# A change to a kernel

A Trainium2 kernel in raw Bass. Each change is traced through the code before it is run; then its result is given, and at the end why.

## The inputs

From the reference program:

~~~python
kernel_name = 'mk_sandwich_d1_jaxref_r8_51b853'
_drawn_inputs = setup_inputs
def setup_inputs(seed: int=0):
    np.random.seed(seed)
    _w = jnp.asarray
    def _L0_attn_setup():
        import jax, jax.numpy as jnp
        import numpy as np
        import math
        D_MODEL = 128
        NUM_HEADS = 16
        D_HEAD = D_MODEL // NUM_HEADS
        BATCH = 4
        SEQ = 256
        def _trunc_normal(key, shape, sd):
            return sd * jax.random.truncated_normal(key, -3.0, 3.0, shape, dtype=jnp.float32)
        key = jax.random.key(seed)
        kx, kq, kk, kv, ko = jax.random.split(key, 5)
        sd = (2.0 / (NUM_HEADS * D_HEAD + D_MODEL)) ** 0.5
        x = jax.random.normal(kx, (BATCH, SEQ, D_MODEL), dtype=jnp.float32)
        WQ = _trunc_normal(kq, (NUM_HEADS, D_HEAD, D_MODEL), sd)
        WK = _trunc_normal(kk, (NUM_HEADS, D_HEAD, D_MODEL), sd)
        WV = _trunc_normal(kv, (NUM_HEADS, D_HEAD, D_MODEL), sd)
        WO = _trunc_normal(ko, (NUM_HEADS, D_MODEL, D_HEAD), sd)
        return {'x': x, 'WQ': WQ, 'WK': WK, 'WV': WV, 'WO': WO}
    _L0_attn_in = _L0_attn_setup()
    def _L0_ffn_setup():
        import jax, jax.numpy as jnp
        import numpy as np
        E, D, F = (8, 128, 512)
        B, S = (4, 256)
        def _layernorm(x, g, b, eps=1e-05):
            mu = jnp.mean(x, axis=-1, keepdims=True)
            var = jnp.var(x, axis=-1, keepdims=True)
            return (x - mu) * jax.lax.rsqrt(var + eps) * g + b
        key = jax.random.key(seed)
        ks = jax.random.split(key, 5)
        return {'input_features': jax.random.normal(ks[0], (B, S, D), jnp.float32), 'centroids': jax.random.normal(ks[1], (E, D), jnp.float32) * 0.1, 'ln_g': jnp.ones((E, D), jnp.float32), 'ln_b': jnp.zeros((E, D), jnp.float32), 'w1': jax.random.normal(ks[2], (E, F, D), jnp.float32) * (1.0 / np.sqrt(D).astype(np.float32)), 'b1': jnp.zeros((E, F), jnp.float32), 'w2': jax.random.normal(ks[3], (E, D, F), jnp.float32) * (1.0 / np.sqrt(F).astype(np.float32)), 'b2': jnp.zeros((E, D), jnp.float32)}
    _L0_ffn_in = _L0_ffn_setup()
    _d = {'L0_attn_x': _L0_attn_in['x'], 'L0_attn_WQ': _L0_attn_in['WQ'], 'L0_attn_WK': _L0_attn_in['WK'], 'L0_attn_WV': _L0_attn_in['WV'], 'L0_attn_WO': _L0_attn_in['WO'], 'L0_ffn_centroids': _L0_ffn_in['centroids'], 'L0_ffn_ln_g': _L0_ffn_in['ln_g'], 'L0_ffn_ln_b': _L0_ffn_in['ln_b'], 'L0_ffn_w1': _L0_ffn_in['w1'], 'L0_ffn_b1': _L0_ffn_in['b1'], 'L0_ffn_w2': _L0_ffn_in['w2'], 'L0_ffn_b2': _L0_ffn_in['b2']}
    _x0 = _d['L0_attn_x']
    _d['L0_attn_x'] = jax.random.normal(jax.random.fold_in(jax.random.key(seed), 1), (16, 256, 128), dtype=_x0.dtype)
    del _x0
    return _d
def setup_inputs(seed=0):
    import zlib
    import numpy as np
    out = dict(_drawn_inputs(seed))
    spreads = {'L0_ffn_ln_g': (1.0, 0.2),
     'L0_ffn_ln_b': (0.0, 0.368),
     'L0_ffn_b1': (0.0, 0.375),
     'L0_ffn_b2': (0.0, 0.271)}
    factors = {}
    for name, (base, spread) in spreads.items():
        noise = np.random.default_rng([zlib.crc32(name.encode()), seed]).standard_normal(out[name].shape)
        drawn = base * np.exp(spread * noise) if base else spread * noise
        out[name] = jnp.asarray(drawn.astype(out[name].dtype))
    for name, factor in factors.items():
        out[name] = (out[name] * factor).astype(out[name].dtype)
    return out
~~~

## The kernel

This version passes the check below. Parts that the changes do not touch are left out, as marked.

~~~python
from contextlib import ExitStack
import numpy as np
import concourse.bass as bass
from concourse import mybir
ALU = mybir.AluOpType
ACT = mybir.ActivationFunctionType
AX_X = mybir.AxisListType.X
F32 = mybir.dt.float32
BF16 = mybir.dt.bfloat16
I32 = mybir.dt.int32
U32 = mybir.dt.uint32
P = 128
EPS = 1e-5
NEG = -1e30
class Nth:
# ... lines 16 to 19 left out
    def times(self, a, b=0):
        return a * self.k + b
    def turns(self, ring, a, b=0):
        return a * (self.k // ring) + b
    def slot(self, ring):
        return self.k % ring
    def follows(self, n):
        return self.k >= n
    def pick(self, table, width=1, step=1, b=0):
        at = self.times(step, b)
        return table[:, at:at + width]
def sandwich_kernel(nc, x, attn_w, w1x, w2t, b2, cent_t, out):
    B, SEQ, D = x.shape
    NH = 16
    DH = D // NH
    E = w1x.shape[0]
    F = w2t.shape[1] // E
    NT = B * SEQ // P
    FC = F // P
    FX = F + 2 + FC
    assert w1x.shape[2] == FX
    NG = NH // 4
    SCALE = float(DH) ** -0.5
    ST = NT + E - 1
    TOK, GATE, EPSV, BIAS, RSTD, GAIN = range(D, D + 6)
    ROW = D + 6
    CAP = (NT + 1) * P
    BASE = P * P
    assert (E - 1) * (NT + 1) + NT - P <= 2 * P
    assert D == P and SEQ == 2 * P and B % 2 == 0
    RING = 3
    UB, XR, OR, WR, ZR = 3, 14, 4, 4, 4
# ... lines 52 to 56 left out
    with ExitStack() as ctx:
        def sb(name, shape, dt=F32):
            return ctx.enter_context(nc.sbuf_tensor(name, shape, dt))
        def ps(name, shape, dt=F32):
            return ctx.enter_context(nc.psum_tensor(name, shape, dt))
        def sem(name):
            return ctx.enter_context(nc.semaphore(name))
        wat = sb("wat", [P, 4, D])
        w1s = sb("w1s", [P, WR, FX])
        w2_tab = sb("w2_tab", [P, E * FC * D])
        b2_tab = sb("b2_tab", [P, E * D])
        cent = sb("cent", [P, E])
        ident = sb("ident", [P, P])
        identb = sb("identb", [P, P], BF16)
        causal = sb("causal", [P, 4, P], BF16)
        before = sb("before", [P, P])
        beforeb = sb("beforeb", [P, P], BF16)
        ones = sb("ones", [P, P])
        onesb = sb("onesb", [P, P], BF16)
        mhalf = sb("mhalf", [P, NT])
        x_all = sb("x_all", [P, NT, D])
        pay = sb("pay", [P, RING, 2, ROW])
# ... lines 79 to 85 left out
        xn = sb("xn", [P, RING, 2, D])
        xnT = sb("xnT", [P, RING, SEQ])
        qkp = sb("qkp", [P, RING, 6, SEQ], BF16)
        res1 = sb("res1", [P, 2, SEQ])
        aug = sb("aug", [P, 2 * RING * NH * SEQ], BF16)
        augv = aug[:, :].rearrange("p (s r h t) -> p s r h t", s=2, r=RING, h=NH)
        qaug, kaug = augv[:, 0], augv[:, 1]
        nmf = sb("nmf", [P, RING, NH, 2])
        nmp = sb("nmp", [P, RING, 2, 2, 16], BF16)
        nmT = sb("nmT", [32, RING, 2, P], BF16)
# ... lines 96 to 103 stand in the diff
        st_ln = sb("st_ln", [P, 2, 2, 6])
# ... lines 105 to 111 left out
        wo = sb("wo", [P, D])
        centc = sb("centc", [P, E])
        fT = sb("fT", [P, 2, P])
        aff = sb("aff", [P, NT, E])
# ... lines 116 to 125 left out
        run = sb("run", [P, NT + 1, E], BF16)
        run0 = sb("run0", [P, E])
        rank = sb("rank", [P, NT, E])
# ... lines 129 to 132 left out
        cnt = sb("cnt", [P, E])
        ends = sb("ends", [P, E], I32)
# ... lines 135 to 142 left out
        def carve(table, *shapes):
            flat = table[:].rearrange("p a b c d -> p (a b c d)" if len(table.shape) == 5 else
                                      "p a b c -> p (a b c)" if len(table.shape) == 4 else "p a b -> p (a b)")
            at, views = 0, []
# ... lines 147 to 157 left out
        nh, nT, hs, zb, zf, zn, zo = carve(vaug, (2, D), (2, P), (2, FC, P), (2, D), (ZR, D), (2, D), (OR, D))
# ... lines 159 to 162 left out
        nbz = sb("nbz", [P, ZR])
# ... lines 164 to 171 stand in the diff
                 "otr_r rden_d on_d onT_r onT_d y_r y_d "
                 "ln_st ln_ag ln_ve ln_rs x2_d fT_r wo_st wo_ag wo_d cm_r cm_d am_d fT_d ar_r ar_d id_in "
                 "ln_sh chosen ex_d al_p al_d run_d pw_d pf_d pos_d total_r tl ends_d rt pads "
                 "nh_d xsT_r nT_d h_r ha_d hd_d z_r zb_d zf_d st_z agg_z ve_z rs_z nb_z zn_d zo_d").split()
# ... lines 176 to 184 left out
        STATS = [(0, 2), (2, 2 * RING), (2 * RING, 4 * RING), (4 * RING, NT // 2 + 2 * RING), (NT // 2 + 2 * RING, NT)]
        block = ctx.enter_context(nc.Block())
# ... lines 187 to 192 stand in the diff
                return S[:, p, c * P:(c + 1) * P]
# ... lines 194 to 203 left out
        def column(t, n):
            return w1s[:, t.slot(WR), F + n:F + n + 1]
        def expert(eng, t):
            return eng.value_load(t.pick(eidx)[0:1], min_val=0, max_val=E - 1)
        def at(i, stage):
            b = i.plus(stage)
            return b if 0 <= b.k <= LAST else None
        def pad(eng, experts):
            for e in experts:
                end = eng.value_load(ends[0:1, e:e + 1], min_val=e * CAP, max_val=(e + 1) * CAP - P)
                eng.dma_start(xs_dram[bass.ds(end, P), :], fill[:, :]).then_inc(s["pads"], 16)
        @block.sync
        def _(sp):
            xv = x.rearrange("b (t p) d -> p (b t) d", p=P)
            sp.dma_start(x_all[:, 0:2, :], xv[:, 0:2, :]).then_inc(s["x_in"], 16)
            sp.dma_start(wat[:, :, :], attn_w.rearrange("k p n -> p k n")).then_inc(s["w_attn"], 16)
            sp.dma_start(x_all[:, 2:2 * RING, :], xv[:, 2:2 * RING, :]).then_inc(s["x_next"], 16)
            sp.dma_start(x_all[:, 2 * RING:NT, :], xv[:, 2 * RING:NT, :]).then_inc(s["x_rest"], 16)
# ... lines 222 to 227 left out
            def parts_in(b):
                p = b.slot(RING)
                sp.wait_ge(qk_w[p], b.turns(RING, 16, 16))
                if b.follows(RING):
                    sp.wait_ge(s["st1_r"], b.times(NG, -NG * (RING - 1)))
# ... lines 233 to 240 left out
            def shift(b, half):
                p = b.slot(RING)
                sp.wait_ge(s["sh_d"], b.times(2, half + 1))
                if b.follows(RING):
                    sp.wait_ge(s["st1_r"], b.times(NG, -NG * (RING - 1)))
                sp.dma_start(qaug[SHIFT:P, p, 8 * half:8 * half + 8].rearrange("c h (q t) -> c (h q) t", t=P),
                             nmT[:, p, half]).then_inc(sh_in[half], 16)
# ... lines 248 to 256 left out
            def step(i):
# ... lines 258 to 269 left out
                if i.k == 0:
                    sp.dma_start(cent[:, :], cent_t).then_inc(s["w_cent"], 16)
# ... lines 272 to 274 left out
            sp.wait_ge(s["ends_d"], 1)
# ... lines 276 to 284 left out
            def rows_in(t):
# ... lines 286 to 290 left out
                sp.dma_start(xs[:, q], xs_dram[bass.ds(row, P), :]).then_inc(xs_in[q], 16)
# ... lines 292 to 309 left out
        def _(pool):
# ... lines 311 to 325 left out
            def low(b):
# ... lines 327 to 330 left out
                g.tensor_tensor(part(p, 2), res1[:, :, :], part(p, 1), op=ALU.subtract).then_inc(s["parts_d"], 1)
            def select(i, gr):
                v = p0[:, gr % 2, :, 0:P]
                pool.wait_ge(s["exp0"], i.times(NG, gr + 1))
                g.affine_select(out=v, in_=v, compare_op=ALU.is_ge, fill=0.0, base=0,
                                pattern=[[0, 4], [1, P]], channel_multiplier=-1).then_inc(s["sel0"], 1)
                pool.wait_ge(s["exp1"], i.times(NG, gr + 1))
# ... lines 338 to 340 left out
            def power(b, n):
                pool.wait_ge(s["ln_ve"], b.times(2, n + 1))
                if n == 0:
                    ins = g.tensor_tensor(rs_y[:, :], ve_y[:, :], mhalf[:, 0:2], op=ALU.pow)
                else:
                    ins = g.tensor_tensor(pay[:, b.slot(RING), :, RSTD:RSTD + 2], ve_x2[:, :, :],
                                          mhalf[:, 0:4].rearrange("p (t n) -> p t n", n=2), op=ALU.pow)
                ins.then_inc(s["ln_rs"], 1)
            def number(b):
                pool.wait_ge(s["x2_d"], b.times(1, 1))
                g.tensor_copy(pay[:, b.slot(RING), :, TOK].bitcast(I32), b.pick(tokid, 2, 2)).then_inc(s["id_in"], 1)
            def scatter(b, t):
# ... lines 353 to 358 left out
                g.indirect_dma_start(out=xs_dram, out_offset=bass.IndirectOffsetOnAxis(ap=pos[:, p, t:t + 1].bitcast(U32), axis=0),
                                     in_=pay[:, p, t, :], in_offset=None).then_inc(scat[p], 16)
# ... lines 361 to 363 left out
            g.memset(ones[:, :], 1.0).then_inc(s["consts"], 1)
            g.tensor_copy(identb[:, :], ident[:, :]).then_inc(s["consts"], 1)
# ... lines 366 to 374 left out
            g.iota(tokid[:, :], [[P, NT]], base=0, channel_multiplier=1).then_inc(s["ids_r"], 1)
# ... lines 376 to 384 left out
            g.iota(fill[:, TOK:TOK + 1].bitcast(I32), [[0, 1]], base=NT * P, channel_multiplier=1).then_inc(s["ids_r"], 1)
# ... lines 386 to 390 left out
            def step(i):
                t, ln, last = at(i, 0), at(i, -2), at(i, -4)
# ... lines 393 to 434 left out
        def _(act):
            a = nc.scalar
            def xnT_out(b):
                p = b.slot(RING)
# ... lines 439 to 451 stand in the diff
                a.activation(part(p, 1), res1[:, :, :], ACT.Copy).then_inc(s["mid_d"], 1)
            def shift_out(b, half):
                act.wait_ge(s["shT_r"], b.times(2, half + 1))
# ... lines 455 to 461 stand in the diff
                if b.follows(RING):
# ... lines 463 to 470 stand in the diff
                    act.wait_ge(s["pv"], i.times(NG, gr - 1))
                a.activation(p0[:, gr % 2], ST0[:, :, :], ACT.Exp, scale=SCALE).then_inc(s["exp0"], 1)
            def exp_far(i, gr):
                act.wait_ge(s["st1_r"], i.times(NG, gr + 1))
                a.activation(p1[:, gr % 2], ST1[:, :, :], ACT.Exp, scale=SCALE).then_inc(s["exp1"], 1)
# ... lines 476 to 504 stand in the diff
                a.activation(i.pick(eneg, 2, 2), i.pick(amaxr, 2, 2), ACT.Exp, scale=-1.0).then_inc(s["ex_d"], 1)
            def normalise_x(b):
# ... lines 507 to 509 left out
                for t in (0, 1):
                    src = b.pick(x_all, 1, 2, t).rearrange("p o d -> p (o d)")
# ... lines 512 to 524 left out
            def step(i):
                t, new, nxt, old, l2, ln, last = (at(i, n) for n in (0, 3, 1, -1, -2, -3, -4))
# ... lines 527 to 529 left out
                    y_out(l2)
                if t:
                    exp_far(t, 0)
                    shift_out(t, 1)
                if new:
                    normalise_x(new)
                if old:
                    o_out(old, 1)
                if ln:
                    fT_out(ln)
                if t:
                    exp_near(t, 1)
# ... lines 542 to 546 left out
                if ln or last:
                    affinities_and_ranks_out(i.plus(-3), ln, last)
                if t:
                    exp_far(t, 2)
                if nxt:
                    shift_out(nxt, 0)
                if nxt:
                    v_out(nxt)
                if t:
                    o_out(t, 0)
                if t:
                    exp_near(t, 3)
                if old:
                    onT_out(old)
# ... lines 561 to 564 left out
                if ln:
# ... lines 566 to 569 left out
            act.wait_ge(s["ends_d"], 1)
            pad(act, range(1, E, 2))
            def normalise(t):
                q = t.slot(XR)
                act.wait_ge(xs_in[q], t.turns(XR, 16, 16))
                if t.follows(2):
                    act.wait_ge(s["xsT_r"], t.times(1, -1))
                a.activation(nh[:, t.slot(2)], xs[:, q, 0:D], ACT.Identity, scale=xs[:, q, GAIN:GAIN + 1],
                             bias=xs[:, q, BIAS:BIAS + 1]).then_inc(s["nh_d"], 1)
            def apply(t):
# ... lines 580 to 583 left out
                a.activation(zn[:, p], zf[:, z], ACT.Identity, scale=rsz[:, z:z + 1], bias=nbz[:, z:z + 1])\
                    .then_inc(s["zn_d"], 1)
            def enter(t):
                p = t.slot(2)
                act.wait_ge(w1_in[t.slot(WR)], t.turns(WR, 16, 16))
# ... lines 589 to 595 stand in the diff
                act.wait_ge(s["h_r"], t.times(2, 1))
                if t.follows(2):
                    act.wait_ge(s["z_r"], t.times(1, -1))
                for c in range(NA):
                    last = a.activation(hs[:, p, c], hidden(p, c), ACT.Relu, bias=column(t, 2 + c))
# ... lines 601 to 611 left out
            tiles(act, tile_step)
# ... lines 613 to 649 stand in the diff
                if n == 0:
# ... lines 651 to 669 left out
            def scores_near(i, gr):
# ... lines 671 to 673 left out
                if i.k > 0 or gr > 0:
                    pe.wait_ge(s["exp0"], i.times(NG, gr))
# ... lines 676 to 679 left out
            def scores_far(i, gr):
                p = i.slot(RING)
                if i.k > 0 or gr > 0:
                    pe.wait_ge(s["exp1"], i.times(NG, gr))
                for j in range(4):
                    h = 4 * gr + j
# ... lines 686 to 752 stand in the diff
                transpose_x(Nth(n))
# ... lines 754 to 765 left out
            def step(i):
                t, new, nxt, old, l2, ln, last = (at(i, n) for n in (0, 3, 1, -1, -2, -3, -4))
                for gr in range(NG):
# ... lines 769 to 771 left out
                        scores_by_query(nxt, gr, 0)
# ... lines 773 to 779 stand in the diff
                        affinities_and_ranks(i.plus(-3), ln, last)
                    if gr == 3 and old:
                        transpose_on(old)
# ... lines 783 to 788 left out
                    if gr == 0 and old:
                        weigh_values(old, 3)
                    if gr == 0 and ln:
# ... lines 792 to 799 stand in the diff
                        project_qk(new)
# ... lines 801 to 803 left out
                        transpose_x(new)
# ... lines 805 to 812 stand in the diff
            def enter(t):
                p = t.slot(2)
# ... lines 815 to 821 stand in the diff
                pe.wait_ge(s["nT_d"], t.times(1, 1))
                for c in range(FC):
                    if t.follows(2) and c in (0, NA):
                        pe.wait_ge(s["hd_d" if c else "ha_d"], t.times(1, -1))
                    last = mm(hidden(p, c), w1s[:, t.slot(WR), c * P:(c + 1) * P], nT[:, p], start=True, stop=True)
                    if c in (NA - 1, FC - 1):
                        last.then_inc(s["h_r"], 1)
            def down_(t):
# ... lines 830 to 832 left out
                if t.follows(2):
                    pe.wait_ge(s["zb_d"], t.times(1, -1))
# ... lines 835 to 841 stand in the diff
                if n := tile(t, 2):
# ... lines 843 to 848 left out
            tiles(pe, tile_step)
# ... lines 850 to 855 stand in the diff
                    lo, hi = lo + k, min(lo + k + 1, hi)
                for t in range(lo, hi):
                    ins = v.bn_stats(stx[:, t], x_all[:, t])
                    if t == STATS[n][1] - 1:
                        ins.then_inc(s["st_x"], 1)
# ... lines 861 to 872 left out
            def x_bias(n):
                lo, hi = STATS[n]
                dve.wait_ge(s["rs_x"], n + 1)
                v.scalar_tensor_tensor(out=nbx[:, lo:hi], in0=mvx[:, lo:hi, 0], scalar=-1.0, in1=rsx[:, lo:hi],
                                       op0=ALU.mult, op1=ALU.mult).then_inc(s["nb_x"], 1)
            def normalise_x(b):
                p = b.slot(RING)
                for t in (0, 1):
                    src = b.pick(x_all, 1, 2, t).rearrange("p o d -> p (o d)")
                    last = v.tensor_scalar(xn[:, p, t], src, b.pick(mvx, 1, 2, t)[:, :, 0], b.pick(rsx, 1, 2, t),
                                           ALU.subtract, ALU.mult)
                last.then_inc(s["xn_r"], 1)
            def residue(b):
# ... lines 886 to 892 stand in the diff
                n = 3 * gr + u
# ... lines 894 to 904 left out
            def shift_parts(b, half):
                p = b.slot(RING)
                src = nmf[:, p, 8 * half:8 * half + 8].rearrange("p h q -> p (h q)")
                dve.wait_ge(s["red"], b.times(12, 6 * half + 6))
                if b.follows(RING):
                    dve.wait_ge(s["shT_r"], b.times(2, half + 1 - 2 * RING))
# ... lines 911 to 925 stand in the diff
                if n == 1:
                    dve.wait_ge(s["wo_st"], 1)
                    v.bn_aggr(mv_wo[:, :], st_wo[:, :]).then_inc(s["wo_ag"], 1)
                if n == 2:
                    dve.wait_ge(s["wo_ag"], 1)
# ... lines 931 to 937 stand in the diff
                    return lambda t: yb[:, b.slot(RING), t]
                return lambda t: pay[:, b.slot(RING), t, 0:D]
            def moments(b, n):
                return mv_x2[:, b.slot(2)] if n else mv_y[:, :]
            def ln_stats(b, n):
                dve.wait_ge(s[("y_d", "x2_d")[n]], b.times(1, 1))
# ... lines 944 to 973 left out
            def choose(b, n):
                if n == 0:
                    dve.wait_ge(s["ar_d"], b.times(1, 1))
                    v.tensor_reduce(b.pick(amax, 2, 2), b.pick(aff, 2, 2), op=ALU.max, axis=AX_X).then_inc(s["chosen"], 1)
# ... lines 978 to 998 left out
            def scale_max(b):
                dve.wait_ge(s["chosen"], b.times(4, 1))
                dve.wait_ge(s["ln_rs"], b.times(2, 2))
                v.tensor_tensor(b.pick(amaxr, 2, 2), b.pick(amax, 2, 2), pay[:, b.slot(RING), :, RSTD],
                                ALU.mult).then_inc(s["am_d"], 1)
            def alphas(b, n):
# ... lines 1005 to 1009 left out
                else:
                    dve.wait_ge(s["al_p"], b.times(1, 1))
                    v.reciprocal(pay[:, b.slot(RING), :, GATE], b.pick(eneg, 2, 2)).then_inc(s["al_d"], 1)
            def ln_shift(b):
                row = pay[:, b.slot(RING)]
                dve.wait_ge(s["ln_rs"], b.times(2, 2))
                v.scalar_tensor_tensor(out=row[:, :, BIAS], in0=moments(b, 1)[:, :, 0], scalar=-1.0, in1=row[:, :, GAIN],
                                       op0=ALU.mult, op1=ALU.mult).then_inc(s["ln_sh"], 1)
            def place(b, n):
                if n == 0:
                    dve.wait_ge(s["ar_d"], b.times(1, 2))
                    v.tensor_tensor(b.pick(posw, 2, 2), b.pick(rank, 2, 2), b.pick(hot, 2, 2),
                                    ALU.mult).then_inc(s["pw_d"], 1)
                if n == 1:
                    dve.wait_ge(s["pw_d"], b.times(1, 1))
                    v.tensor_reduce(b.pick(posf, 2, 2), b.pick(posw, 2, 2), op=ALU.add, axis=AX_X).then_inc(s["pf_d"], 1)
                if n == 2:
                    dve.wait_ge(s["pf_d"], b.times(1, 1))
                    v.tensor_scalar(pos[:, b.slot(RING)], b.pick(posf, 2, 2), float(BASE), None, ALU.add).then_inc(s["pos_d"], 1)
            dve.wait_ge(s["rs_x"], 1)
            normalise_x(Nth(0))
            dve.wait_ge(s["x_next"], 16)
            x_stats(1)
# ... lines 1033 to 1039 stand in the diff
            v.memset(qaug[:, 1].bitcast(F32), 0.0).then_inc(s["qzero"], 1)
            v.memset(qaug[:, 2].bitcast(F32), 0.0).then_inc(s["qzero"], 1)
# ... lines 1042 to 1044 left out
            x_stats(2)
            x_variance(2)
# ... lines 1047 to 1054 stand in the diff
                if gr % 2:
                    shift_parts(Nth(0), gr // 2)
# ... lines 1057 to 1059 left out
            def step(i):
                new, nxt, old = at(i, 3), at(i, 1), at(i, -1)
# ... lines 1062 to 1071 left out
                    x_bias(i.k + 2)
                if l2:
# ... lines 1074 to 1081 stand in the diff
                    ln_variance(l2, 0)
# ... lines 1083 to 1089 stand in the diff
                    maxima_and_stats(i, nxt, 1, 2)
                if nxt:
# ... lines 1092 to 1143 left out
            def link(ins):
                chain[0] += 1
# ... lines 1146 to 1153 stand in the diff
            cur, n = 0, 1
            while n < E:
                v.tensor_copy(ntile[:, cur + 1, 0:n], ntile[:, cur, 0:n])
                link(v.tensor_tensor(ntile[:, cur + 1, n:E], ntile[:, cur, n:E], ntile[:, cur, 0:E - n], ALU.add))
# ... lines 1158 to 1167 left out
            v.tensor_scalar(rows_at[:, :], rowf[:, 1], float(E * CAP), None, ALU.min).then_inc(s["rt"], 1)
# ... lines 1169 to 1171 left out
            def relu(t):
# ... lines 1173 to 1177 left out
                for c in range(NA, FC):
                    last = v.tensor_scalar(hs[:, p, c], hidden(p, c), column(t, 2 + c), 0.0, ALU.add, ALU.max)
                last.then_inc(s["hd_d"], 1)
            def add_bias(t):
# ... lines 1182 to 1188 stand in the diff
                if t.follows(ZR):
                    dve.wait_ge(s["zn_d"], t.times(1, 1 - ZR))
                v.scalar_tensor_tensor(out=zf[:, z], in0=zb[:, p], scalar=xs[:, q, GATE:GATE + 1], in1=xs[:, q, 0:D],
                                       op0=ALU.mult, op1=ALU.add).then_inc(s["zf_d"], 1)
# ... lines 1193 to 1203 left out
            def z_bias(t):
                z = t.slot(ZR)
                dve.wait_ge(s["rs_z"], t.times(1, 1))
                v.scalar_tensor_tensor(out=nbz[:, z:z + 1], in0=mvz[:, z, 0:1], scalar=-1.0, in1=rsz[:, z:z + 1],
                                       op0=ALU.mult, op1=ALU.mult).then_inc(s["nb_z"], 1)
            def add_x(t):
# ... lines 1210 to 1213 left out
                v.tensor_tensor(zo[:, t.slot(OR)], zn[:, p], xs[:, q, 0:D], ALU.add).then_inc(s["zo_d"], 1)
# ... lines 1215 to 1233 left out
def kernel(L0_attn_x, L0_attn_WQ, L0_attn_WK, L0_attn_WV, L0_attn_WO, L0_ffn_centroids, L0_ffn_ln_g, L0_ffn_ln_b,
# ... lines 1235 to 1237 left out
    nh, dh, d = L0_attn_WQ.shape
# ... lines 1239 to 1245 stand in the diff
                          np.asarray(L0_ffn_b1).reshape(e, f // 128, 128).transpose(0, 2, 1)], axis=2)
    arrays = {"x": L0_attn_x, "attn_w": attn_w, "w1x": w1x, "w2t": w2t,
              "b2": L0_ffn_b2, "cent_t": np.asarray(L0_ffn_centroids).T}
    nc = bacc.Bacc("TRN2", target_bir_lowering=False, num_devices=1)
    ins, args = {}, {}
    for name, value in arrays.items():
        value = np.ascontiguousarray(value)
        ins[f"in_{name}"] = value
        args[name] = nc.dram_tensor(f"in_{name}", value.shape, mybir.dt.from_np(value.dtype), kind="ExternalInput").ap()
# ... lines 1255 to 1257 left out
~~~

## The check

Each version is built for the chip and then run in the instruction-level simulator with its race detector on. The run must end, and the outputs must be finite and agree with the reference within bounds. A version can fail by a data race, a semaphore race, a deadlock, NaN or inf, wrong values, a read of memory that it has not written, or a refusal by the build. The simulator fills memory that was never written with NaN and refuses most reads of bytes that still belong to an earlier tile.

## Change 1, to the kernel above

~~~diff
--- before.py
+++ after.py
@@ -96,8 +96,8 @@
         vaug = sb("vaug", [P, RING, 2, NH, 32])
         p0 = sb("p0", [P, 2, 4, SEQ])
         p1 = sb("p1", [P, 2, 4, P])
-        oT = sb("oT", [P, 4, SEQ])
-        rden = sb("rden", [P, 2, NH])
+        oT = sb("oT", [P, 2, SEQ])
+        rden = sb("rden", [P, 2 * NH])
         on = sb("on", [P, 2, NH, DH])
         onT = sb("onT", [P, SEQ])
         yb = sb("yb", [P, RING, 2, D])
@@ -164,8 +164,9 @@
         S = ps("S", [P, 2, 512])
         ST0 = ps("ST0", [P, 4, SEQ])
         ST1 = ps("ST1", [P, 4, P])
-        O = ps("O", [P, 2, 2, SEQ])
-        M = ps("M", [P, 512])
+        O = ps("O", [P, 2, SEQ])
+        MA = ps("MA", [P, 512])
+        MB = ps("MB", [P, 512])
         names = ("w_attn w_cent w_ffn x_in x_next x_rest qzero kone ids_r consts pmem vmem vones "
                  "st_x agg_x ve_x rs_x nb_x xn_r xnT_r xnT_d qk_r hi_d r1_d mid_d parts_d "
                  "v_r v_d s_r red nm_hi nm_d shT_r sh_d st0_r st1_r exp0 exp1 sel0 sel1 pv o_ev "
@@ -187,6 +188,8 @@
         LAST = B - 1
         def part(p, c):
             return qkp[:, p, c:6 - c:5 - 2 * c, :]
+        def vgroups(p):
+            return vaug[:, p].rearrange("p t (a o j) n -> p (t a) o j n", o=2, j=4)
         NA = FC // 2
         def hidden(p, c):
             if c < NA:
@@ -439,13 +442,13 @@
                 act.wait_ge(s["xnT_r"], b.times(1, 1))
                 if b.follows(RING):
                     act.wait_ge(s["v_r"], b.times(1, 1 - RING))
-                a.activation(xnT[:, p], M[:, 0:SEQ], ACT.Copy).then_inc(s["xnT_d"], 1)
+                a.activation(xnT[:, p], MA[:, 0:SEQ], ACT.Copy).then_inc(s["xnT_d"], 1)
             def high(b):
                 p = b.slot(RING)
                 act.wait_ge(s["qk_r"], b.times(1, 1))
                 if b.follows(RING):
                     act.wait_ge(qk_w[p], b.turns(RING, 16))
-                a.activation(part(p, 0), M[:, :].rearrange("p (s t) -> p s t", s=2), ACT.Copy).then_inc(s["hi_d"], 1)
+                a.activation(part(p, 0), MB[:, :].rearrange("p (s t) -> p s t", s=2), ACT.Copy).then_inc(s["hi_d"], 1)
             def middle(b):
                 p = b.slot(RING)
                 act.wait_ge(s["r1_d"], b.times(1, 1))
@@ -455,7 +458,7 @@
                 if b.follows(RING):
                     act.wait_ge(sh_in[half], b.times(16, 16 * (1 - RING)))
                 p = b.slot(RING)
-                a.activation(nmT[:, p, half], M[:, 0:P // 2].bitcast(BF16)[0:32, 0:P], ACT.Copy).then_inc(s["sh_d"], 1)
+                a.activation(nmT[:, p, half], (MA, MB)[half][:, 0:P // 2].bitcast(BF16)[0:32, 0:P], ACT.Copy).then_inc(s["sh_d"], 1)
             def v_out(b):
                 p = b.slot(RING)
                 act.wait_ge(s["v_r"], b.times(1, 1))
@@ -463,8 +466,10 @@
                     act.wait_ge(s["pv"], b.times(NG, NG * (1 - RING)))
                 else:
                     act.wait_ge(s["vones"], p + 1)
-                a.activation(vaug[:, p, :, :, 0:DH], M[:, 0:SEQ].rearrange("p (t h d) -> p t h d", t=2, d=DH),
-                             ACT.Copy).then_inc(s["v_d"], 1)
+                src = MB[:, 0:SEQ].rearrange("p (g o j d) -> p g o j d", o=2, j=4, d=DH)
+                for odd in (0, 1):
+                    last = a.activation(vgroups(p)[:, :, odd, :, 16 * odd:16 * odd + DH], src[:, :, odd], ACT.Copy)
+                last.then_inc(s["v_d"], 1)
             def exp_near(i, gr):
                 act.wait_ge(s["st0_r"], i.times(NG, gr + 1))
                 if i.k > 0 or gr >= 2:
@@ -476,29 +481,29 @@
             def o_out(i, half):
                 act.wait_ge(s["pv"], i.times(NG, 2 * half + 2))
                 if i.follows(1):
-                    act.wait_ge(s["otr_r"], i.times(2))
-                a.activation(oT[:, 2 * half:2 * half + 2], O[:, half], ACT.Copy).then_inc(s["o_ev"], 1)
+                    act.wait_ge(s["otr_r"], i.times(1))
+                a.activation(oT[:, half], O[:, half], ACT.Copy).then_inc(s["o_ev"], 1)
             def onT_out(i):
                 act.wait_ge(s["onT_r"], i.times(1, 1))
                 if i.follows(1):
                     act.wait_ge(s["y_r"], i.times(1))
-                a.activation(onT[:, :], M[:, 0:SEQ], ACT.Copy).then_inc(s["onT_d"], 1)
+                a.activation(onT[:, :], MA[:, 0:SEQ], ACT.Copy).then_inc(s["onT_d"], 1)
             def y_out(i):
                 act.wait_ge(s["y_r"], i.times(1, 1))
                 if i.follows(RING):
                     act.wait_ge(s["x2_d"], i.times(1, 1 - RING))
-                a.activation(yb[:, i.slot(RING)], M[:, 0:SEQ].rearrange("p (t d) -> p t d", t=2), ACT.Copy).then_inc(s["y_d"], 1)
+                a.activation(yb[:, i.slot(RING)], MA[:, 0:SEQ].rearrange("p (t d) -> p t d", t=2), ACT.Copy).then_inc(s["y_d"], 1)
             def fT_out(i):
                 act.wait_ge(s["fT_r"], i.times(1, 1))
                 if i.follows(1):
                     act.wait_ge(s["ar_r"], i.times(1))
-                a.activation(fT[:, :, :], M[:, 0:SEQ].rearrange("p (t n) -> p t n", t=2), ACT.Copy).then_inc(s["fT_d"], 1)
+                a.activation(fT[:, :, :], MA[:, 0:SEQ].rearrange("p (t n) -> p t n", t=2), ACT.Copy).then_inc(s["fT_d"], 1)
             def affinities_and_ranks_out(n, ln, last):
                 act.wait_ge(s["ar_r"], n.times(1, 1))
                 if ln:
-                    ins = a.activation(ln.pick(aff, 2, 2), M[:, 0:2 * E].rearrange("p (t e) -> p t e", e=E), ACT.Copy)
+                    ins = a.activation(ln.pick(aff, 2, 2), MB[:, 0:2 * E].rearrange("p (t e) -> p t e", e=E), ACT.Copy)
                 if last:
-                    ins = a.activation(last.pick(rank, 2, 2), M[:, 2 * E:4 * E].rearrange("p (t e) -> p t e", e=E), ACT.Copy)
+                    ins = a.activation(last.pick(rank, 2, 2), MB[:, 2 * E:4 * E].rearrange("p (t e) -> p t e", e=E), ACT.Copy)
                 ins.then_inc(s["ar_d"], 1)
             def exp_negative(i):
                 act.wait_ge(s["am_d"], i.times(1, 1))
@@ -589,7 +594,7 @@
                 act.wait_ge(s["xsT_r"], t.times(1, 1))
                 if t.follows(2):
                     act.wait_ge(s["h_r"], t.times(2, -2))
-                a.activation(nT[:, p], (M, ST1[:, 0])[p][:, 0:P], ACT.Identity, scale=column(t, 0),
+                a.activation(nT[:, p], (MA, ST1[:, 0])[p][:, 0:P], ACT.Identity, scale=column(t, 0),
                              bias=column(t, 1)).then_inc(s["nT_d"], 1)
             def relu(t):
                 p = t.slot(2)
@@ -613,37 +618,37 @@
         @block.tensor
         def _(pe):
             mm = nc.tensor.matmul
-            m_free = [[]]
-            def take_m():
-                for name, value in m_free[0]:
+            m_free = [[], []]
+            def take_m(k):
+                for name, value in m_free[k]:
                     pe.wait_ge(s[name], value)
             def transpose_x(b):
-                take_m()
+                take_m(0)
                 pe.wait_ge(s["xn_r"], b.times(1, 1))
                 for t in (0, 1):
-                    last = nc.tensor.transpose(M[:, t * P:(t + 1) * P], xn[:, b.slot(RING), t], ident[:, :])
+                    last = nc.tensor.transpose(MA[:, t * P:(t + 1) * P], xn[:, b.slot(RING), t], ident[:, :])
                 last.then_inc(s["xnT_r"], 1)
                 m_free[0] = [("xnT_d", b.times(1, 1))]
             def project_qk(b):
-                take_m()
+                take_m(1)
                 pe.wait_ge(s["xnT_d"], b.times(1, 1))
                 for w in (0, 1):
-                    last = mm(M[:, w * SEQ:(w + 1) * SEQ], wat[:, w], xnT[:, b.slot(RING)], start=True, stop=True)
+                    last = mm(MB[:, w * SEQ:(w + 1) * SEQ], wat[:, w], xnT[:, b.slot(RING)], start=True, stop=True)
                 last.then_inc(s["qk_r"], 1)
-                m_free[0] = [("hi_d", b.times(1, 1)), ("r1_d", b.times(1, 1))]
+                m_free[1] = [("hi_d", b.times(1, 1)), ("r1_d", b.times(1, 1))]
             def project_v(b):
-                take_m()
+                take_m(1)
                 for t in (0, 1):
-                    last = mm(M[:, t * P:(t + 1) * P], xnT[:, b.slot(RING), t * P:(t + 1) * P], wat[:, 2],
+                    last = mm(MB[:, t * P:(t + 1) * P], xnT[:, b.slot(RING), t * P:(t + 1) * P], wat[:, 2],
                               start=True, stop=True)
                 last.then_inc(s["v_r"], 1)
-                m_free[0] = [("v_d", b.times(1, 1))]
+                m_free[1] = [("v_d", b.times(1, 1))]
             def transpose_shift(b, half):
-                take_m()
+                take_m(half)
                 pe.wait_ge(s["nm_d"], b.times(2, half + 1))
-                nc.tensor.transpose(M[:, 0:P // 2].bitcast(BF16)[0:32, 0:P],
+                nc.tensor.transpose((MA, MB)[half][:, 0:P // 2].bitcast(BF16)[0:32, 0:P],
                                     nmp[:, b.slot(RING), half].rearrange("p c r -> p (c r)"), identb[:, :]).then_inc(s["shT_r"], 1)
-                m_free[0] = [("sh_d", b.times(2, half + 1))]
+                m_free[half] = [("sh_d", b.times(2, half + 1))]
             def scores_by_query(b, gr, u):
                 p = b.slot(RING)
                 n = 3 * gr + u
@@ -686,67 +691,69 @@
                     last = mm(ST1[:, j], kaug[:, p, h, P:SEQ], qaug[:, p, h, P:SEQ], start=True, stop=True)
                 last.then_inc(s["st1_r"], 1)
             def weigh_values(i, gr):
-                p = i.slot(RING)
+                p, odd = i.slot(RING), gr % 2
                 if gr == 0:
                     pe.wait_ge(s["v_d"], i.times(1, 1))
-                if i.k > 0 and gr % 2 == 0:
+                if i.k > 0 and not odd:
                     pe.wait_ge(s["o_ev"], i.times(2, gr // 2 - 1))
                 pe.wait_ge(s["sel0"], i.times(NG, gr + 1))
                 for j in range(4):
-                    mm(O[32 * j:32 * j + 32, gr // 2, gr % 2, :], vaug[:, p, 0, 4 * gr + j], p0[:, gr % 2, j],
-                       start=True, stop=False)
+                    mm(O[32 * j:32 * j + 32, gr // 2, :], vaug[:, p, 0, 4 * gr + j], p0[:, odd, j],
+                       start=not odd, stop=False)
                 pe.wait_ge(s["sel1"], i.times(NG, gr + 1))
                 for j in range(4):
-                    last = mm(O[32 * j:32 * j + 32, gr // 2, gr % 2, P:SEQ], vaug[:, p, 1, 4 * gr + j], p1[:, gr % 2, j],
-                              start=False, stop=True)
+                    last = mm(O[32 * j:32 * j + 32, gr // 2, P:SEQ], vaug[:, p, 1, 4 * gr + j], p1[:, odd, j],
+                              start=False, stop=bool(odd))
                 last.then_inc(s["pv"], 1)
-            def transpose_o(i, qb):
-                take_m()
+            def transpose_o(i):
+                take_m(1)
                 pe.wait_ge(s["o_ev"], i.times(2, 2))
-                for gr in range(NG):
-                    last = nc.tensor.transpose(M[:, gr * P:(gr + 1) * P], oT[:, gr, qb * P:(qb + 1) * P], ident[:, :])
+                for qb in (0, 1):
+                    for half in (0, 1):
+                        at = 2 * qb + half
+                        last = nc.tensor.transpose(MB[:, at * P:(at + 1) * P], oT[:, half, qb * P:(qb + 1) * P], ident[:, :])
                 last.then_inc(s["otr_r"], 1)
-                m_free[0] = [("on_d", i.times(2, qb + 1))]
+                m_free[1] = [("on_d", i.times(1, 1))]
             def transpose_on(i):
-                take_m()
-                pe.wait_ge(s["on_d"], i.times(2, 2))
+                take_m(0)
+                pe.wait_ge(s["on_d"], i.times(1, 1))
                 for qb in (0, 1):
-                    last = nc.tensor.transpose(M[:, qb * P:(qb + 1) * P], on[:, qb].rearrange("p h v -> p (h v)"), ident[:, :])
+                    last = nc.tensor.transpose(MA[:, qb * P:(qb + 1) * P], on[:, qb].rearrange("p h v -> p (h v)"), ident[:, :])
                 last.then_inc(s["onT_r"], 1)
                 m_free[0] = [("onT_d", i.times(1, 1))]
             def project_o(i):
-                take_m()
+                take_m(0)
                 if i.k == 0:
                     pe.wait_ge(s["wo_d"], 1)
                 for qb in (0, 1):
-                    last = mm(M[:, qb * P:(qb + 1) * P], onT[:, qb * P:(qb + 1) * P], wo[:, :], start=True, stop=True)
+                    last = mm(MA[:, qb * P:(qb + 1) * P], onT[:, qb * P:(qb + 1) * P], wo[:, :], start=True, stop=True)
                 last.then_inc(s["y_r"], 1)
                 m_free[0] = [("y_d", i.times(1, 1))]
             def transpose_f(i):
-                take_m()
+                take_m(0)
                 pe.wait_ge(s["x2_d"], i.times(1, 1))
                 for t in (0, 1):
-                    last = nc.tensor.transpose(M[:, t * P:(t + 1) * P], pay[:, i.slot(RING), t, 0:D], ident[:, :])
+                    last = nc.tensor.transpose(MA[:, t * P:(t + 1) * P], pay[:, i.slot(RING), t, 0:D], ident[:, :])
                 last.then_inc(s["fT_r"], 1)
                 m_free[0] = [("fT_d", i.times(1, 1))]
             def centroid_sums():
-                take_m()
+                take_m(1)
                 pe.wait_ge(s["w_cent"], 16)
-                mm(M[:, 0:E], ones[:, :], cent[:, :], start=True, stop=True).then_inc(s["cm_r"], 1)
-                m_free[0] = [("cm_d", 1)]
+                mm(MB[:, 0:E], ones[:, :], cent[:, :], start=True, stop=True).then_inc(s["cm_r"], 1)
+                m_free[1] = [("cm_d", 1)]
             def affinities_and_ranks(n, ln, last):
-                take_m()
+                take_m(1)
                 if ln:
                     pe.wait_ge(s["fT_d"], ln.times(1, 1))
                     for t in (0, 1):
-                        ins = mm(M[:, t * E:(t + 1) * E], fT[:, t], centc[:, :], start=True, stop=True)
+                        ins = mm(MB[:, t * E:(t + 1) * E], fT[:, t], centc[:, :], start=True, stop=True)
                 if last:
                     pe.wait_ge(s["run_d"], last.times(2, 2))
-                    rank_m = M[:, 2 * E:4 * E].rearrange("p (t e) -> p t e", e=E)
+                    rank_m = MB[:, 2 * E:4 * E].rearrange("p (t e) -> p t e", e=E)
                     mm(rank_m, beforeb[:, :], last.pick(hot, 2, 2), start=True, stop=False)
                     ins = mm(rank_m, onesb[:, :], last.pick(run, 2, 2), start=False, stop=True)
                 ins.then_inc(s["ar_r"], 1)
-                m_free[0] = [("ar_d", n.times(1, 1))]
+                m_free[1] = [("ar_d", n.times(1, 1))]
             pe.wait_ge(s["consts"], 2)
             pe.wait_ge(s["w_attn"], 16)
             for n in (0, 1):
@@ -773,7 +780,7 @@
                     if gr == 0 and l2:
                         project_o(l2)
                     if gr == 1 and old:
-                        transpose_o(old, 0)
+                        transpose_o(old)
                     if gr == 2 and i.k == 1:
                         centroid_sums()
                     if gr == 2 and (ln or last):
@@ -792,8 +799,6 @@
                         transpose_f(ln)
                     if gr > 0 and t:
                         weigh_values(t, gr - 1)
-                    if gr == 1 and old:
-                        transpose_o(old, 1)
                     if gr == 2 and nxt:
                         transpose_shift(nxt, 0)
                     if gr == 3 and new:
@@ -805,8 +810,8 @@
                     if gr == 2 and nxt:
                         project_v(nxt)
             iterations(pe, step)
-            take_m()
-            mm(M[:, 0:E], onesb[:, :], run[:, NT], start=True, stop=True).then_inc(s["total_r"], 1)
+            take_m(0)
+            mm(MA[:, 0:E], onesb[:, :], run[:, NT], start=True, stop=True).then_inc(s["total_r"], 1)
             pe.wait_ge(s["rt"], 1)
             pe.wait_ge(s["w_ffn"], 16 * (E + 1))
             kept = {}
@@ -815,7 +820,7 @@
                 pe.wait_ge(s["nh_d"], t.times(1, 1))
                 if t.follows(2):
                     pe.wait_ge(s["nT_d"], t.times(1, -1))
-                nc.tensor.transpose((M, ST1[:, 0])[p][:, 0:P], nh[:, p], ident[:, :]).then_inc(s["xsT_r"], 1)
+                nc.tensor.transpose((MA, ST1[:, 0])[p][:, 0:P], nh[:, p], ident[:, :]).then_inc(s["xsT_r"], 1)
             def up(t):
                 p = t.slot(2)
                 pe.wait_ge(w1_in[t.slot(WR)], t.turns(WR, 16, 16))
@@ -835,7 +840,7 @@
                 for c in range(FC):
                     if c == NA:
                         pe.wait_ge(s["hd_d"], t.times(1, 1))
-                    last = mm(O[:, p, 0, 0:D], hs[:, p, c], w2_tab[:, bass.ds(e * (FC * D) + c * D, D)],
+                    last = mm((O[:, 0], MB)[p][:, 0:D], hs[:, p, c], w2_tab[:, bass.ds(e * (FC * D) + c * D, D)],
                               start=(c == 0), stop=(c == FC - 1))
                 last.then_inc(s["z_r"], 1)
             def tile_step(t):
@@ -850,6 +855,9 @@
         @block.vector
         def _(dve):
             v = nc.vector
+            def ones_of_values(p):
+                v.memset(vgroups(p)[:, :, 0, :, DH:DH + 1], 1.0)
+                v.memset(vgroups(p)[:, :, 1, :, 16 + DH:17 + DH], 1.0).then_inc(s["vones"], 1)
             def x_stats(n, k=None):
                 lo, hi = STATS[n]
                 if k is not None:
@@ -886,7 +894,7 @@
                 dve.wait_ge(s["hi_d"], b.times(1, 1))
                 if b.follows(1):
                     dve.wait_ge(s["parts_d"], b.times(1))
-                v.tensor_tensor(res1[:, :, :], M[:, :].rearrange("p (s t) -> p s t", s=2), part(b.slot(RING), 0),
+                v.tensor_tensor(res1[:, :, :], MB[:, :].rearrange("p (s t) -> p s t", s=2), part(b.slot(RING), 0),
                                 ALU.subtract).then_inc(s["r1_d"], 1)
             def maxima(b, gr, u):
                 p = b.slot(RING)
@@ -911,15 +919,15 @@
                 v.tensor_copy(nmp[:, p, half, 0], src).then_inc(s["nm_hi"], 1)
                 dve.wait_ge(s["nm_hi"], b.times(2, half + 1))
                 v.tensor_tensor(nmp[:, p, half, 1], src, nmp[:, p, half, 0], ALU.subtract).then_inc(s["nm_d"], 1)
-            def divide(i, qb):
-                mo = M[:, :].rearrange("p (h n) -> p h n", n=32)
-                dve.wait_ge(s["otr_r"], i.times(2, qb + 1))
-                v.reciprocal(rden[:, qb], mo[:, :, DH]).then_inc(s["rden_d"], 1)
-                dve.wait_ge(s["rden_d"], i.times(2, qb + 1))
+            def divide(i):
+                mo = MB[:, :].rearrange("p (h n) -> p h n", n=16)
+                dve.wait_ge(s["otr_r"], i.times(1, 1))
+                v.reciprocal(rden[:, :], mo[:, :, DH]).then_inc(s["rden_d"], 1)
+                dve.wait_ge(s["rden_d"], i.times(1, 1))
                 if i.follows(1):
                     dve.wait_ge(s["onT_r"], i.times(1))
-                v.tensor_tensor(on[:, qb], mo[:, :, 0:DH], rden[:, qb].unsqueeze(2).to_broadcast([P, NH, DH]),
-                                ALU.mult).then_inc(s["on_d"], 1)
+                v.tensor_tensor(on[:, :, :, :].rearrange("p b h d -> p (b h) d"), mo[:, :, 0:DH],
+                                rden[:, :].unsqueeze(2).to_broadcast([P, 2 * NH, DH]), ALU.mult).then_inc(s["on_d"], 1)
             def centre_wo(n):
                 if n == 0:
                     v.bn_stats(st_wo[:, :], wat[:, 3]).then_inc(s["wo_st"], 1)
@@ -931,7 +939,7 @@
                     v.tensor_scalar(wo[:, :], wat[:, 3], mv_wo[:, 0:1], None, ALU.subtract).then_inc(s["wo_d"], 1)
             def centre_centroids():
                 dve.wait_ge(s["cm_r"], 1)
-                v.scalar_tensor_tensor(out=centc[:, :], in0=M[:, 0:E], scalar=-1.0 / D, in1=cent[:, :],
+                v.scalar_tensor_tensor(out=centc[:, :], in0=MB[:, 0:E], scalar=-1.0 / D, in1=cent[:, :],
                                        op0=ALU.mult, op1=ALU.add).then_inc(s["cm_d"], 1)
             def ln_src(b, n):
                 if n == 0:
@@ -1033,7 +1041,7 @@
             x_variance(1)
             v.memset(vaug[:, 0], 0.0).then_inc(s["vmem"], 1)
             dve.wait_ge(s["vmem"], 1)
-            v.memset(vaug[:, 0, :, :, DH:DH + 1], 1.0).then_inc(s["vones"], 1)
+            ones_of_values(0)
             dve.wait_ge(s["rs_x"], 2)
             normalise_x(Nth(1))
             residue(Nth(0))
@@ -1047,8 +1055,8 @@
             v.memset(vaug[:, 1], 0.0)
             v.memset(vaug[:, 2], 0.0).then_inc(s["vmem"], 1)
             dve.wait_ge(s["vmem"], 2)
-            v.memset(vaug[:, 1, :, :, DH:DH + 1], 1.0).then_inc(s["vones"], 1)
-            v.memset(vaug[:, 2, :, :, DH:DH + 1], 1.0).then_inc(s["vones"], 1)
+            ones_of_values(1)
+            ones_of_values(2)
             for gr in range(NG):
                 for u in range(3):
                     maxima(Nth(0), gr, u)
@@ -1074,8 +1082,6 @@
                     ln_aggregate(l2, 0)
                 if nxt:
                     maxima_and_stats(i, nxt, 1, 0)
-                if old:
-                    divide(old, 0)
                 if nxt:
                     maxima_and_stats(i, nxt, 1, 1)
                 if l2:
@@ -1083,7 +1089,7 @@
                 if l4:
                     alphas(l4, 0)
                 if old:
-                    divide(old, 1)
+                    divide(old)
                 if l4:
                     alphas(l4, 1)
                 if nxt:
@@ -1146,8 +1152,8 @@
                 ins.then_inc(s["tl"], 1)
                 dve.wait_ge(s["tl"], chain[0])
             dve.wait_ge(s["total_r"], 1)
-            v.tensor_scalar(ends[:, :], M[:, 0:E], float(BASE), None, ALU.add).then_inc(s["ends_d"], 1)
-            link(v.tensor_tensor(cnt[:, :], M[:, 0:E], starts[:, :], ALU.subtract))
+            v.tensor_scalar(ends[:, :], MA[:, 0:E], float(BASE), None, ALU.add).then_inc(s["ends_d"], 1)
+            link(v.tensor_tensor(cnt[:, :], MA[:, 0:E], starts[:, :], ALU.subtract))
             link(v.tensor_tensor(above[:, :, :], cnt[:, :].unsqueeze(2).to_broadcast([P, E, NT]),
                                  steps[:, :].unsqueeze(1).to_broadcast([P, E, NT]), ALU.is_gt))
             link(v.tensor_reduce(ntile[:, 0], above[:, :, :], op=ALU.add, axis=AX_X))
@@ -1182,7 +1188,7 @@
                 p = t.slot(2)
                 e = kept.pop(t.k)
                 dve.wait_ge(s["z_r"], t.times(1, 1))
-                v.tensor_tensor(zb[:, p], O[:, p, 0, 0:D], b2_tab[:, bass.ds(e * D, D)], ALU.add).then_inc(s["zb_d"], 1)
+                v.tensor_tensor(zb[:, p], (O[:, 0], MB)[p][:, 0:D], b2_tab[:, bass.ds(e * D, D)], ALU.add).then_inc(s["zb_d"], 1)
             def residual(t):
                 p, z, q = t.slot(2), t.slot(ZR), t.slot(XR)
                 dve.wait_ge(s["zb_d"], t.times(1, 1))
@@ -1239,7 +1245,8 @@
     e, f, _ = L0_ffn_w1.shape
     attn_w = np.stack([np.asarray(w).transpose(2, 1, 0).reshape(d, nh * dh) for w in (L0_attn_WQ, L0_attn_WK)]
                       + [np.asarray(L0_attn_WV).reshape(nh * dh, d).T]
-                      + [np.asarray(L0_attn_WO).transpose(0, 2, 1).reshape(nh * dh, d)])
+                      + [np.asarray(L0_attn_WO).transpose(0, 2, 1).reshape(2, 2, 4, dh, d).transpose(0, 2, 1, 3, 4)
+                         .reshape(nh * dh, d)])
     w2t = np.asarray(L0_ffn_w2).reshape(e, d, f // 128, 128).transpose(3, 0, 2, 1).reshape(128, -1)
     w1x = np.concatenate([np.asarray(L0_ffn_w1).transpose(0, 2, 1), np.asarray(L0_ffn_ln_g)[:, :, None],
                           np.asarray(L0_ffn_ln_b)[:, :, None],
~~~

### Trace

Step 1. Hunks in order.
- `oT` becomes [P,2,SEQ], `rden` [P,32].
- `O` shrinks from [P,2,2,SEQ] to [P,2,SEQ]; `M` becomes `MA` and `MB`.
- `vgroups` view is added.
- ACT evacuations: xnT, onT, y, fT and shift half 0 from MA; qk, v, shift half 1, affinities and ranks from MB.
- `v_out` is two activations; `o_out` waits `otr_r` at i.
- FFN `enter` uses MA or ST1.
- PE: `take_m(k)` with two lists; `weigh_values` accumulates two groups into one O half; `transpose_o` runs once.
- The final total goes to MA; `down_` uses (O[:,0], MB)[p].
- DVE: `ones_of_values`, `residue`, one `divide`, `centre_centroids`, `ends`, `cnt`, `add_bias` follow.
- Host: the WO rows are permuted.

Step 2. PSUM space. S is 4 KiB (2 banks), ST0 4 KiB (2), ST1 2 KiB (1), O now 2*256*4 = 2 KiB (1), MA 1, MB 1. The sum is 8 banks, so it fits. Formerly `O[:, half]` was 2*256*4 = 2 KiB, a bank per half. Now both halves lie in one bank.

Step 3. Does the V layout match? MB column is 128t + 8h + d with h = 8a+4o+j. `src` splits it as g=(t a), o, j, d, so `src[:, :, odd]` is [P,4,4,8], the same shape as the `vgroups` slice. Even groups fill 0:8 with a one at 8; odd groups fill 16:24 with a one at 24; `vmem` zeros come first. All 32 columns of the weights are defined, and the unused ones are zero.

Step 4. Is the accumulation sound? For half 0, gr 0 j=0 has `start=not odd` True over 256 columns of quadrant 0; the P:SEQ matmul has start False and adds; gr 1 adds in both. Then gr 2 starts half 1 and clears the bits of the bank in those quadrants, half 0 included. Half 0 is complete by then, since gr 1 was issued earlier and matmuls complete in program order. At the next trip gr 0 clears half 1's bits after `weigh_values(old, 3)`, which is issued at gr == 0 ahead of gr 1's `weigh_values(t, 0)`. The Trainium skill says only bits are cleared, not data, so values survive.

Step 5. Head order. After `transpose_o`, column at*128 + 32j + 16o + n with at = 2qb+half gives `mo` row 16qb + 8half + 2j + o. `on[:, qb]` is thus ordered (half, j, o). The host's `reshape(2, 2, 4, dh, d).transpose(0, 2, 1, 3, 4)` gives (a, j, o). These agree. `rden` has 32 entries, matching 2*NH.

Step 6. Counts. `otr_r`, `rden_d` and `on_d` now rise once per batch. `divide(0)` waits otr_r 1 and rden_d 1; `transpose_on(0)` waits on_d 1; `o_out(1, ·)` waits otr_r 1; `divide(1)` waits onT_r 1. For the last b = 15 the values are 16, 16, 16 and 15. They balance.

Step 7. MA and MB reuse. Each `take_m(k)` waits on the reader of that bank's previous user: qk on hi_d and r1_d, transpose_o on on_d, centroid on cm_d. The total takes MA after its last reader. `run[:, NT]` was covered by the earlier `run_d` wait in `affinities_and_ranks`. In the FFN, t=1 writes MB after `rt`; DVE's `place` waited ar_d on that same queue before reaching `rt`. The MA transpose of t=0 also follows `rt`, after DVE read MA for `ends` and `cnt`. z of even and odd tiles uses O's bank and MB, which are distinct.

Step 8. Deadlock? At gr 2 the affinities need on_d of `old`. DVE's `divide(old)` stands after `maxima_and_stats(i, nxt, 1, 2)`, whose scores belong to gr 1, and the former second `divide` stood in the same place. No new cycle appears. Positions in left-out lines cannot be checked.

Step 9. O's bank between PE and ACT: does anything keep PE's writes apart from ACT's reads of the other half? The PSUM page of the Trainium skill states that a TensorE write and a ScalarE read of one bank and quadrant collide even at disjoint columns, so columns do not separate them.

First, `weigh_values(t, 0)` against `o_out(old, 1)`. At gr == 1 PE runs `transpose_o(old)` beforehand, with `pe.wait_ge(s["o_ev"], i.times(2, 2))`, which covers that read. This pair is ordered.

Second, `weigh_values(old, 3)` against `o_out(old, 0)`. It waits sel0 of group 3, which needs `exp_near(old, 3)`, placed after `o_out` on the ACT queue. This pair is ordered too.

Third, `weigh_values(t, 2)`, writing O[:,1], against `o_out(t, 0)`, reading O[:,0]. The wait is `pe.wait_ge(s["o_ev"], i.times(2, gr // 2 - 1))`. For i=1 it is o_ev >= 2, which `o_out(0, 1)` supplies; `o_out(1, 0)` is the third increment. For i=0 there is no o_ev wait at all, and for i=15 it is 30 where 31 would be needed.

Step 10. Do the other waits in front of the third pair order it? sel0 >= 4i+3 comes from exp0 of group 2. No line is left out between `o_out(t, 0)` and `exp_near(t, 3)`, so `exp_near(t, 2)` precedes `o_out`. sel1 >= 4i+3 comes from exp1 of group 2, and `exp_far(t, 2)` is printed before `o_out(t, 0)`. `scores_far(t, 3)` waits exp1 >= 4i+3, again that earlier activation. `transpose_on(old)` waits on MA's previous reader and on_d; at i=0 it does not run. A MA reader such as `shift_out(nxt, 0)` is ahead of `o_out` on ACT. `project_v`'s `v_d` is waited on by MB users, and `v_out` also precedes `o_out`.

In the other direction, `o_out(t, 0)` waits pv >= 4i+2, which is group 1 only, so nothing places it after group 2 either. Lines 783 to 788 are left out; a `scores_near(nxt, 0)` there would wait for `exp_near(t, 3)` and close the gap. Lines 769 and 770, at the head of each gr, seem the likelier home of `scores_near`, and at gr 3 that call waits only for `exp_near(t, 2)`.

Step 11. Before the change these two accesses hit separate banks, and the unchanged threshold sufficed. With one bank, PE may write quadrant j of O while ACT reads all four quadrants of it. ACT reads 256 columns just when PE enters gr 3, so a real overlap is plausible as well as unordered.

Step 12. Weighing. Layout, accumulation, counts and the split of M hold. The remaining fault is the unordered pair `weigh_values(t, 2)` and `o_out(t, 0)` in O's single bank, present from i=0. The numbers would probably be right, since the bytes differ. The forecast is a race report as a PSUM bank conflict. The residual doubt is a hidden ordering in the left-out PE lines, or a detector that looks at bytes only.

Verdict before the run: it fails with a data race (chance of passing: 27 in 100).

### Result

The version failed with a data race.

~~~text
PsumBankConflict: PSUM bank conflict (core 0): PE WRITE(O) and the earlier Activation READ(O) both use PSUM bank 5, partitions 0-31, and nothing orders them: the earlier instruction is Activation instruction #26 and engine PE is only synchronized with Activation instructions through #22.
Prior Instruction I-2549 : ACT Activation wait:S[pv]>=2 out=[dt.float32@oT_set:[[512, 128], [1, 256]]] in=[dt.float32@O_set:[[512, 128], [1, 256]], 0, 1, 0] func=ActivationFunctionType.Copy  update:S[o_ev]++1
Current Instruction I-4301 :  PE Matmult wait:S[sel0]>=3 out=[dt.float32@O_set+256:[[512, 32], [1, 256]]] in=[dt.float32@p0_set:[[2048, 128], [1, 256]], dt.float32@vaug_set+256:[[3072, 128], [1, 32]]] start_tensor_calc=True stop_tensor_calc=False tile_size=(128, 32) tile_position=(0, 0) 
  Fi
~~~

## Trying a fix

Step 9 names it: I-4301 is `weigh_values(0, 2)` writing `O_set+256` on `sel0` >= 3; I-2549 is `o_out(0, 0)`, Activation #26, while PE is synchronized only through #22. The message breaks off at "Fi". Group 2 needs `o_ev` at 2i+1, at i=0 too.

~~~diff
--- before.py
+++ after.py
@@ -695,6 +695,6 @@
                 if gr == 0:
                     pe.wait_ge(s["v_d"], i.times(1, 1))
-                if i.k > 0 and not odd:
-                    pe.wait_ge(s["o_ev"], i.times(2, gr // 2 - 1))
+                if not odd and (i.k > 0 or gr > 0):
+                    pe.wait_ge(s["o_ev"], i.times(2, gr // 2))
                 pe.wait_ge(s["sel0"], i.times(NG, gr + 1))
                 for j in range(4):
~~~

Group 2 now waits for `o_out(i, 0)`, and group 0 for 2i, which `transpose_o(old)` already demands. The new wait should not deadlock: `o_out(i, 0)` needs `pv` 4i+2 and, in the printed ACT order, outputs that PE produces by gr 2. The next `o_ev` increment needs group 3, so no early one can race the wait. The remaining risk is a second fault, in the `MA` and `MB` order or in left-out lines, that this one hid. Chance of passing: 84 in 100.

The patched version passed the check.

The pass confirms that `i.times(2, gr // 2)` orders the pair; the patched version was not run on a chip. It cures the fault, giving up the overlap of `weigh_values(t, 2)` with `o_out(t, 0)`. For the wait of group 0 the next `o_ev` increment is that of `o_out(i, 0)`, which needs group 1, still after that wait. "PE produces by gr 2" guessed at left-out lines for `scores_far(t, 2)`.

## Why change 1 failed

Two engines that touch one PSUM bank and quadrant need an order between them even when their columns are disjoint: the rule is in the message and the PSUM page of the Trainium skill. Before the change each half of `O` filled its own bank, so group 2 needed no wait for the read of half 0. By that page an actual overlap on a chip raises `PSUM_COLLISION` and corrupts reads (not run).

The trace in hindsight. The forecast of a data race was right. Steps 9 and 10 decided it, and both hold on the point: step 9 found the unordered pair, and step 10 showed that the sel0, sel1 and exp1 waits stop short of that read. Step 8 is false in one detail: by the hunk's line numbers `divide(old)` stands in the old lines 1085 and 1086, after `maxima_and_stats(i, nxt, 1, 1)` and before `maxima_and_stats(i, nxt, 1, 2)`, not after the latter. The former second `divide` did stand in that place, so the verdict does not depend on it. Step 10 guessed at lines 769, 770 and 783 to 788, and step 8 left positions in unprinted lines open. The result settles the doubt about a hidden ordering, and the doubt that the detector looks at bytes only: the two accesses name disjoint columns. The patched version supports steps 3 to 7 in the simulator, since it keeps that code.

To carry over. When a PSUM tensor shrinks so that slices formerly in separate banks share one, recheck the order between every two different engines that access those slices in the same quadrant, two readers included, even where their columns are disjoint.
